# A change to a kernel

A Trainium2 kernel in raw Bass. Each change is traced through the code before it is run; then its result is given, and at the end why.

## The inputs

From the reference program:

~~~python
kernel_name = 'mk_xattn_ffn_d1_seqx_r8_6a6c9f'
~~~

The reference program's inputs, by name, type and shape:

~~~text
x: float32 [16, 256, 128]
ctx_1024: float32 [16, 1601, 128]
mask_BxS2_ik0: int32 [16, 1601]
L0_xattn_Wq: float32 [128, 128]
L0_xattn_bq: float32 [128]
L0_xattn_Wk: float32 [128, 128]
L0_xattn_bk: float32 [128]
L0_xattn_Wv: float32 [128, 128]
L0_xattn_bv: float32 [128]
L0_ffn_norm_scale: float32 [128]
L0_ffn_w_router: float32 [8, 128]
L0_ffn_w_up: float32 [8, 512, 128]
L0_ffn_w_down: float32 [8, 128, 256]
~~~

## The kernel

This version passes the check below. Parts that the changes do not touch are left out, as marked.

~~~python
from contextlib import ExitStack
import concourse.bass as bass
from concourse import mybir
F32 = mybir.dt.float32
F32R = mybir.dt.float32r
I32 = mybir.dt.int32
U32 = mybir.dt.uint32
ALU = mybir.AluOpType
ACT = mybir.ActivationFunctionType
AX = mybir.AxisListType
P = 128
LN_EPS = 1e-5
RMS_EPS = 1e-6
# ... lines 14 to 17 left out
def wait(eng, sem, value):
    if not isinstance(value, int) or value > 0:
        eng.wait_ge(sem, value)
def xattn_moe(nc, x, ctx_rows, ctx_cols, mask, wq_t, wk_t, wv, bq, bk, bv, norm_scale, w_router_t,
              w_up_t, w_down_t, out):
    B, SQ, D = x.shape
    SK = ctx_rows.shape[1]
    E, _, H2 = w_up_t.shape
    H = H2 // 2
    QT = SQ // P
    UNITS = B * QT
# ... lines 29 to 31 left out
    SKE = SCORE_CHUNKS * CW
    TOK = B * SQ
    KT = -(-SK // P)
# ... lines 35 to 39 left out
    PAIRS = B // 2
    RING = 4
    TOP_K = 2
# ... lines 43 to 45 left out
    GB = [TOP_K * n + E - 1 for n in GU]
# ... lines 47 to 50 left out
    W = D + 2
    KEPT = 8
    FILLS = 2 * E - 1
    XR = 12
    YR = 6
# ... lines 56 to 63 stand in the diff
    STORED_EARLY = SUMMED_EARLY // 2
    def group_of(u):
# ... lines 66 to 73 left out
    parts = nc.dram_tensor("parts", [TOP_K * TOK + GROUPS_D * FILLS * P, D], F32, kind="Internal").ap()
# ... lines 75 to 77 left out
    with st:
        def sb(name, shape, dt=F32):
            return st.enter_context(nc.sbuf_tensor(name, shape, dt))
        def sem(name):
            return st.enter_context(nc.semaphore(name))
        wqt_sb = sb("wqt_sb", [P, D])
        wqk_sb = sb("wqk_sb", [P, D])
        side_sb = sb("side_sb", [P, 3])
        wkt_sb = sb("wkt_sb", [P, D])
        wv_sb = sb("wv_sb", [P, D])
        wr_sb = sb("wr_sb", [P, E])
        wup_in = sb("wup_in", [P, H2])
        wup_high = sb("wup_high", [P, E, H2], F32R)
        wup_low = sb("wup_low", [P, E, H2], F32R)
        wdn_sb = sb("wdn_sb", [P, E, HC, D])
# ... lines 93 to 99 stand in the diff
        iota_i = sb("iota_i", [P, E], I32)
        iota_f = sb("iota_f", [P, E])
        x_in = sb("x_in", [P, 2, QT, D])
        xn1 = sb("xn1", [P, 2, QT, D])
        ctx_sb = sb("ctx_sb", [P, 2, KT, D])
# ... lines 105 to 107 left out
        mbias = sb("mbias", [P, 2, SKE])
# ... lines 109 to 122 left out
        smax = sb("smax", [P, RING])
        smax2 = sb("smax2", [P, RING])
        ebias = sb("ebias", [P, RING])
        esum = sb("esum", [P, RING])
        rsum = sb("rsum", [P, RING])
        o_t = sb("o_t", [P, 2, P])
        x1 = sb("x1", [P, RING, D])
# ... lines 130 to 142 stand in the diff
        sdiff = sb("sdiff", [P, 1])
        e2 = sb("e2", [P, 2, 1])
        den = sb("den", [P, 1])
        hot = sb("hot", [P, TOP_K, UNITS, E])
        both = sb("both", [P, UNITS, E], F32R)
        seen = sb("seen", [P, UNITS + GROUPS_D, E], F32R)
        kept = sb("kept", [P, KEPT, TOP_K, W])
        base_all = sb("base_all", [P, UNITS, D])
        place = sb("place", [P, TOP_K, UNITS], I32)
        spot_k = sb("spot_k", [P, TOP_K, 2, E])
        place_f = sb("place_f", [P, TOP_K, 2])
        ones = sb("ones", [P, P])
        before = sb("before", [P, P])
# ... lines 156 to 173 left out
        start_row = sb("start_row", [P, NB], I32)
# ... lines 175 to 181 stand in the diff
        ps = st.enter_context(nc.psum_tensor("ps", [P, 8, BANK], F32))
# ... lines 183 to 185 left out
        ps_misc = ps[:, 7, :]
        RANK = 384
        s_consts_qk = sem("query_key_consts_loaded")
        s_consts = sem("other_consts_loaded")
        s_wdn = sem("down_weights_loaded")
        s_wup = sem("up_weights_loaded")
        s_wup_high = sem("up_weights_high")
        s_wup_low = sem("up_weights_low")
# ... lines 194 to 205 left out
        s_scat = [sem(f"rows_scattered{j}") for j in range(KEPT)]
        s_fill = [sem(f"row_ends_filled{g}") for g in range(GROUPS_D)]
        s_got = [sem(f"parts_loaded{n}") for n in range(UNITS // CH)]
        s_pool = sem("pool_consts_set")
# ... lines 210 to 216 stand in the diff
        s_both = sem("choices_added")
# ... lines 218 to 226 left out
        s_rt = sem("rt_ready")
        s_logits = sem("logits_ready")
# ... lines 229 to 234 left out
        s_pt_act = sem("probs_t_by_act")
# ... lines 236 to 241 left out
        s_xt_low = sem("block_turned_low")
# ... lines 243 to 248 stand in the diff
        s_gth = sem("gt_high_copied")
        s_gtc = sem("gt_split")
        s_qbk = sem("qbk_copied")
        s_pt_dve = sem("probs_t_by_dve")
# ... lines 253 to 259 left out
        s_st2 = sem("ln2_stats")
# ... lines 261 to 272 stand in the diff
        s_w1 = sem("gate1_ready")
# ... lines 274 to 279 left out
        s_hot = sem("choices_marked")
# ... lines 281 to 286 left out
        def is_unit(u):
            return not isinstance(u, int) or 0 <= u < UNITS
# ... lines 289 to 301 stand in the diff
        @block.sync
        def _(sp):
            def load(i, j):
# ... lines 305 to 313 left out
                sp.dma_start(mbias[:, j, 0:SK], mbias_dram[b].partition_broadcast(P)).then_inc(s_mbias[j], 16)
                wait(sp, s_pv, QT * (b - 1))
                sp.dma_start(ctx_sb[:, j, 0:KT - 1],
                             ctx_rows[b][0:(KT - 1) * P].rearrange("(t p) d -> p t d", p=P)).then_inc(s_ctx[j], 16)
                sp.dma_start(ctx_sb[0:TAIL, j, KT - 1], ctx_rows[b][(KT - 1) * P:SK]).then_inc(s_ctx[j], 16)
            def load_expert(e):
                wait(sp, s_wup_low, e)
                sp.dma_start(wup_in[:].unsqueeze(1), w_up_t[bass.ds(e, 1)].rearrange("e d h -> d e h")).then_inc(s_wup, 16)
                sp.dma_start(wdn_sb[:, bass.ds(e, 1)],
                             w_down_t[bass.ds(e, 1)].rearrange("e (c p) d -> p e c d", p=P)).then_inc(s_wdn, 16)
            sp.dma_start(mask_i, mask).then_inc(s_mask, 16)
# ... lines 325 to 332 stand in the diff
            for b in range(2, B):
# ... lines 334 to 342 left out
            def fill_end(g, e):
# ... lines 344 to 347 left out
                sp.dma_start(rows_in[g][bass.ds(row, P)], filler[:, e]).then_inc(s_fill[g], 16)
            def load_block(m):
                g = block_group(m)
                k = (m - FIRST_BLOCK[g]) % CH
                if m == FIRST_BLOCK[g]:
                    sp.wait_ge(s_fill[g], 16 * (E + 1))
                    end = FIRST_UNIT[g] + GU[g]
                    for r in range(KEPT):
                        sp.wait_ge(s_scat[r], 16 * TOP_K * len(range(r, end, KEPT)))
# ... lines 357 to 361 left out
                sp.dma_start(blk_x[:, m % XR], rows_in[g][bass.ds(row, P)]).then_inc(s_blk[m % XR], 16)
            def load_parts(u, n):
# ... lines 364 to 367 left out
                if u == 0:
                    sp.wait_ge(s_exp, UNITS)
                    sp.wait_ge(s_pv, UNITS)
                wait(sp, s_final, -(-(u + n - ROOM) // CH))
                sp.dma_start(got[:, u % ROOM:u % ROOM + n], part_tiles[:, u:u + n]).then_inc(s_got[u // CH], 16)
            def store(n):
                sp.wait_ge(s_final, n + 1)
                us = slice(CH * n, CH * n + CH)
                sp.dma_start(out_tiles[:, CH * n // QT:CH * (n + 1) // QT],
                             base_all[:, us].rearrange("p (b t) d -> p b t d", t=QT)).then_inc(s_stored, 16)
# ... lines 378 to 395 left out
            sp.wait_ge(s_stored, 16 * UNITS // CH)
        N_CONSTS = 4 * 16
        @block.gpsimd
        def _(pool):
            def make_xb(i, j):
                b = 2 * i + j
                pool.wait_ge(s_x[j], 16 * (i + 1))
                wait(pool, s_base, QT * (b - 1))
                wait(pool, s_xn2, QT * (b - 1))
                for t in range(QT):
                    last = pool.tensor_tensor(x1[:, 2 * j + t], x_in[:, j, t], bv_rows[:], ALU.add)
                last.then_inc(s_xb, 1)
            def rstd_of_x(i, j):
                pool.wait_ge(s_ve1, 2 * i + j + 1)
                wait(pool, s_xn1, 2 * i + j)
# ... lines 411 to 421 stand in the diff
                    make_xb(i + 1, 0)
                if k == 1 and is_unit(u):
                    make_xb(i, 1)
# ... lines 425 to 433 stand in the diff
                us = slice(2 * b, 2 * b + 2)
                pool.wait_ge(s_hot, 2 * b + 2)
                pool.tensor_tensor(both[:, us], hot[:, 0, us], hot[:, 1, us], ALU.add).then_inc(s_both, 1)
                pool.wait_ge(s_both, b + 1)
                for n in range(2):
                    wait(pool, s_seen, 2 * b + n)
                    pool.tensor_tensor(seen[:, at + n + 1], seen[:, at + n].bitcast(F32), both[:, 2 * b + n].bitcast(F32),
                                       ALU.add).then_inc(s_seen, 1)
            def name_fillers(g):
                if g > 0:
                    pool.wait_ge(s_fill[g - 1], 16 * (E + 1))
                pool.iota(filler[:, :, D].bitcast(I32), pattern=[[P, FILLS]], base=TOP_K * TOK + g * FILLS * P,
# ... lines 446 to 452 stand in the diff
                u, c = n // TOP_K, n % TOP_K
                b, g = u // 2, group_of(u)
                if n % (2 * TOP_K) == 0:
# ... lines 456 to 458 left out
                pool.indirect_dma_start(rows_in[g], bass.IndirectOffsetOnAxis(ap=place[:, c, u:u + 1], axis=0),
                                        kept[:, u % KEPT, c], None).then_inc(s_scat[u % KEPT], 16)
            for part in (ctxt_high, ctxt_low):
                pool.memset(part[:, :, SK:SKE].bitcast(F32), 0.0).then_inc(s_pad, 1)
# ... lines 463 to 468 stand in the diff
                               pattern=[[-1, P]], channel_multiplier=1).then_inc(s_ident, 1)
            pool.tensor_copy(iota_f[:], iota_i[:]).then_inc(s_iota, 1)
# ... lines 471 to 473 left out
            pool.memset(ones[:], 1.0).then_inc(s_tables, 1)
# ... lines 475 to 485 left out
            pool.tensor_copy(ones_r[:], ones[:]).then_inc(s_tables, 1)
# ... lines 487 to 491 left out
            pool.wait_ge(s_consts, N_CONSTS)
            make_xb(0, 0)
            def slot(u):
                slot_first(u // 4, u % 4)
                b = (u - 6) // 2
                turn = range(4 * b + 2 * (u % 2), 4 * b + 2 * (u % 2) + 2) if u >= 6 else ()
                if turn:
                    scatter(turn[0])
                slot_second(u // 4, u % 4)
                if turn:
                    scatter(turn[1])
                if u % 2 == 0 and 4 <= u:
                    count_batch((u - 4) // 2)
                if u % 2 == 1 and 5 <= u:
                    name_results((u - 5) // 2)
            def send_result(m):
# ... lines 508 to 521 stand in the diff
                if m == LAST_RANK:
                    for n in range(2 * TOP_K):
                        scatter(TOP_K * (UNITS - 2) + n)
                if m == LAST_RANK + 2:
# ... lines 526 to 528 left out
        def _(act):
            act.wait_ge(s_pool, 3)
            act.activation(warm[:], minus_half[:, 0:1], ACT.Exp)
            act.wait_ge(s_mrows, 1)
            act.dma_start(mbias_dram, mbias_rows).then_inc(s_mstore, 16)
            act.wait_ge(s_consts_qk, N_CONSTS)
            def prep_xt(i, j):
                b = 2 * i + j
# ... lines 537 to 542 stand in the diff
                wait(act, s_turned, GROUPS * (u - 1))
                wait(act, s_rsum, u - 3)
                act.activation(probs[:, k % 2], scores[:, 0:SK], ACT.Exp, bias=ebias[:, k:k + 1], scale=SCALE,
                               accum_out=esum[:, k:k + 1]).then_inc(s_exp, 1)
            def slot(i, k):
# ... lines 548 to 563 stand in the diff
                        act.wait_ge(s_turned, GROUPS * u + g + 1)
                        act.activation(probs_t[:, g * BANK:(g + 1) * BANK], ps_turn[:, g % 2],
                                       ACT.Copy).then_inc(s_pt_act, 1)
                    if prep and g == 0:
                        prep_xt(*nxt)
                if is_unit(u + 1):
                    exp_unit(*((i, k + 1) if k < 3 else (i + 1, 0)))
                if is_unit(u):
                    act.wait_ge(s_pv, u + 1)
                    wait(act, s_attn, u - 1)
                    act.activation(o_t[:, k % 2], ps_o[:, 0:P], ACT.Copy).then_inc(s_ot, 1)
                if is_unit(u - 2):
                    act.wait_ge(s_sd, u - 1)
                    wait(act, s_gates, u - 3)
                    act.activation(e2[:, (k - 2) % 2], sdiff[:], ACT.Exp).then_inc(s_e2, 1)
                if k == 1 and is_unit(u):
                    split_up_weights(i)
            def split_ctxt(i, j):
                b = 2 * i + j
                act.wait_ge(s_ctxt, 16 * (b + 1))
                wait(act, s_scores, QT * (b - 1))
# ... lines 585 to 591 stand in the diff
            split_ctxt(0, 1)
            def block_xt(m):
                act.wait_ge(s_bxt, m + 1)
                wait(act, s_up, m - 1)
                act.activation(xt_high[:, m % 2], ps[:, 0, 0:P], ACT.Copy).then_inc(s_xt_high, 1)
            def step(m):
                if is_block(m + 1):
                    block_xt(m + 1)
                if is_block(m):
                    act.wait_ge(s_up, m + 1)
                    wait(act, s_sg, m - 1)
                    act.activation(th[:, m % 2], ps[:, 2 + m % 2, H:H2], ACT.Tanh, scale=0.5).then_inc(s_th, 1)
                if is_block(m - 2):
                    act.wait_ge(s_ht, m - 1)
                    wait(act, s_down, m - 3)
                    act.activation(hid_t[:, m % 2], ps[:, 4 + m % 2, 0:HC * P], ACT.Copy).then_inc(s_htc, 1)
                if is_block(m - 3):
# ... lines 609 to 611 left out
                    act.activation(blk_y[:, n % YR], ps[:, (1, 6)[m % 2], 0:D], ACT.Copy,
                                   scale=blk_x[:, n % XR, D + 1:D + 2]).then_inc(s_y2, 1)
            run(act, slot, lambda: block_xt(0), step)
        @block.vector
        def _(dve):
            def take_waits(n):
                dve.memset(spare[:, n:n + 1], 0.0)
            def ln1_stats(i, j):
                dve.wait_ge(s_x[j], 16 * (i + 1))
                for t in range(QT):
                    last = dve.bn_stats(st1[:, t], x_in[:, j, t])
                last.then_inc(s_st1, 1)
            def ln1_moments(i, j):
                dve.wait_ge(s_st1, 2 * i + j + 1)
                take_waits(0)
                for t in range(QT):
                    last = dve.bn_aggr(mv1[:, t], st1[:, t])
                last.then_inc(s_mv1, 1)
            def ln1_var(i, j):
                dve.wait_ge(s_mv1, 2 * i + j + 1)
                dve.tensor_scalar(ve1[:], mv1[:, :, 1], LN_EPS, None, ALU.add).then_inc(s_ve1, 1)
            def ln1_norm(i, j):
# ... lines 634 to 636 left out
                for t in range(QT):
                    last = dve.tensor_scalar(xn1[:, j, t], x_in[:, j, t], mv1[:, t, 0:1], rstd1[:, t:t + 1],
                                             ALU.subtract, ALU.mult)
                last.then_inc(s_xn1, 1)
            def prep_gt(i, j):
# ... lines 642 to 648 left out
                dve.scalar_tensor_tensor(gt_low[:, j], ps_misc[:, 0:SQ], side_sb[:, 0:1], gt_high[:, j].bitcast(F32),
                                         ALU.add, ALU.subtract).then_inc(s_gtc, 1)
# ... lines 651 to 661 left out
            def bias_sum(i, k):
# ... lines 663 to 666 left out
                dve.tensor_scalar(smax2[:, k:k + 1], smax[:, k:k + 1], qbk[:, j, k % 2:k % 2 + 1], -SCALE, ALU.add,
                                  ALU.mult).then_inc(s_max2, 1)
            def bias(i, k):
                u = 4 * i + k
                dve.wait_ge(s_max2, u + 1)
                dve.scalar_tensor_tensor(ebias[:, k:k + 1], qbk[:, k // 2, k % 2:k % 2 + 1], SCALE, smax2[:, k:k + 1],
                                         ALU.mult, ALU.add).then_inc(s_ebias, 1)
# ... lines 674 to 678 left out
            def post(i, kk):
                u = 4 * i + kk
                r = kk % RING
# ... lines 682 to 684 left out
                dve.scalar_tensor_tensor(x1[:, r], ps_o[:, 0:D], rsum[:, r:r + 1], x1[:, r], ALU.mult,
                                         ALU.add).then_inc(s_x1, 1)
            def ln2_stats(i, kk):
                u = 4 * i + kk
                dve.wait_ge(s_x1, u + 1)
# ... lines 690 to 734 stand in the diff
            def gates_sum(i, kk):
                dve.wait_ge(s_e2, 4 * i + kk + 1)
                dve.tensor_scalar(den[:], e2[:, kk % 2], 1.0, None, ALU.add).then_inc(s_den, 1)
# ... lines 738 to 750 stand in the diff
                w = unit_gates(i, kk)
                dve.tensor_tensor(w[:, 1:2], w[:, 0:1], e2[:, kk % 2], ALU.mult).then_inc(s_gates, 1)
            def split_ctxt(i, j):
# ... lines 754 to 756 left out
                dve.tensor_tensor(ctxt_low[:, j, 0:SK], ctxt_in[:], ctxt_high[:, j, 0:SK].bitcast(F32),
# ... lines 758 to 765 stand in the diff
                wait(dve, s_pv, u)
                dve.tensor_copy(probs_t[0:TAIL, (KT - 1) * P:KT * P],
                                ps_turn[0:TAIL, (GROUPS - 1) % 2, 0:P]).then_inc(s_pt_dve, 1)
            def slot(i, k):
# ... lines 770 to 773 left out
                ln1 = k % 2 == 1 and is_unit(u + 3)
                ahead = (i + 1, k // 2)
                if prep:
                    split_ctxt(*nxt)
                if k == 3 and is_unit(u):
                    split_up_weights(i)
                if not prep and is_unit(u - 3):
                    gates_sum(i, k - 3)
                if ln1:
# ... lines 783 to 792 left out
                    ln1_var(*ahead)
# ... lines 794 to 808 stand in the diff
                    best_difference(i, k - 2)
# ... lines 810 to 819 left out
                if is_unit(u - 1):
# ... lines 821 to 828 stand in the diff
                    best_number(i, k - 2)
                if ln1:
                    ln1_norm(*ahead)
                if prep:
# ... lines 833 to 841 stand in the diff
                    if u == 2 * TABLED[0]:
# ... lines 843 to 848 left out
            dve.tensor_scalar(mbias_rows, mask_i, 0, MASKED, ALU.is_equal, ALU.mult).then_inc(s_mrows, 1)
# ... lines 850 to 856 left out
            dve.tensor_copy(wqk_sb[:], ps_misc[:, 0:D])
            dve.tensor_copy(side_sb[:], ps_misc[:, D:D + 3]).then_inc(s_wqkc, 1)
# ... lines 859 to 863 left out
            bias_sum(0, 0)
# ... lines 865 to 870 stand in the diff
                instruction.then_inc(s_plan, 1)
                dve.wait_ge(s_plan, planned[0])
            TABLED = [FIRST_UNIT[g] // 2 + GU[g] // 2 + 2 for g in range(GROUPS_D)]
            def find_places(b):
# ... lines 875 to 877 left out
                if 2 * b + 2 == FIRST_UNIT[g] + GU[g]:
                    then(dve.tensor_copy(ends_f[:, g], ps_misc[:, RANK + 2 * E:RANK + 3 * E]))
                spots = ps_misc[:, RANK:RANK + 2 * E].rearrange("p (u e) -> p u e", u=2)
                dve.tensor_tensor(spot_k[:], hot[:, :, us], spots.unsqueeze(1).broadcast_to([P, TOP_K, 2, E]),
                                  ALU.mult).then_inc(s_spot, 1)
                dve.wait_ge(s_spot, b + 1)
                dve.tensor_reduce(place_f[:], spot_k[:], AX.X, ALU.add).then_inc(s_summed, 1)
# ... lines 885 to 901 left out
            def table_starts(g):
# ... lines 903 to 905 left out
                dve.scalar_tensor_tensor(start_row[:, FIRST_BLOCK[g]:FIRST_BLOCK[g] + GB[g]], count_f[:, 0:GB[g]], float(P),
                                         start_f[:, 0:GB[g]], ALU.mult, ALU.add).then_inc(s_owner, 1)
# ... lines 908 to 949 left out
        def _(pe):
# ... lines 951 to 953 left out
            def prep_xt(i, j, routed):
# ... lines 955 to 958 left out
                for t in range(QT):
                    last = pe.transpose(ps_misc[:, t * P:(t + 1) * P], xn1[:, j, t], ident[:])
                last.then_inc(s_xt, 1)
            def prep_gt(i, j):
# ... lines 963 to 965 left out
                for t in range(QT):
                    last = pe.matmul(ps_misc[:, SQ + t:SQ + t + 1], xt_sb[:, t * P:(t + 1) * P], side_sb[:, 1:2],
                                     start=True, stop=True)
                last.then_inc(s_gt, 1)
            def score(i, k):
# ... lines 971 to 975 left out
                for c in range(SCORE_CHUNKS):
                    products = ((gt_high, ctxt_high), (gt_high, ctxt_low), (gt_low, ctxt_high))
                    for m, (queries, keys) in enumerate(products):
                        last = pe.matmul(ps_scores[:, c], queries[:, j, (k % 2) * P:(k % 2 + 1) * P],
                                         keys[:, j, c * CW:(c + 1) * CW], start=m == 0, stop=m == len(products) - 1)
                last.then_inc(s_scores, 1)
            def turn(i, k, g):
# ... lines 983 to 985 left out
                if g < 2:
                    wait(pe, *((s_pt_act, 3 * u) if g == 0 else (s_pt_dve, u)))
                else:
                    pe.wait_ge(s_pt_act, 3 * u + g - 1)
                for t in range(4 * g, min(4 * g + 4, KT)):
                    n = batch_part(t)
                    last = pe.transpose(ps_turn[0:n, g % 2, (t - 4 * g) * P:(t - 4 * g + 1) * P],
                                        probs[:, k % 2, t * P:t * P + n], ident[:])
                last.then_inc(s_turned, 1)
            def times_ctx(i, k, g):
# ... lines 996 to 1000 left out
                if g < GROUPS - 1:
                    pe.wait_ge(s_pt_act, 3 * u + g + 1)
                else:
                    pe.wait_ge(s_pt_dve, u + 1)
                for t in range(4 * g, min(4 * g + 4, KT)):
                    n = batch_part(t)
                    last = pe.matmul(ps_o[:, 0:P], ctx_sb[0:n, j, t], probs_t[0:n, t * P:(t + 1) * P],
                                     start=t == 0, stop=t == KT - 1)
                if g == GROUPS - 1:
                    last.then_inc(s_pv, 1)
            def route(i, kk):
                pe.wait_ge(s_rtc, 4 * i + kk + 1)
                pe.matmul(ps_misc[:, 0:E], xnt[:, kk % 2], wr_sb[:], start=True, stop=True).then_inc(s_logits, 1)
            def slot(i, k):
                u = 4 * i + k
                nxt = (i, k // 2 + 1) if k < 2 else (i + 1, 0)
                prep = k % 2 == 0 and is_unit(u + 2)
                if is_unit(u + 1):
                    score(*((i, k + 1) if k < 3 else (i + 1, 0)))
                if is_unit(u - 2):
                    pe.wait_ge(s_xn2, u - 1)
                    wait(pe, s_lg, u - 2)
                    if k % 2 == 0:
# ... lines 1024 to 1030 stand in the diff
                if is_unit(u):
                    turn(i, k, 0)
                if is_unit(u - 2):
                    route(i, k - 2)
                if is_unit(u):
                    turn(i, k, 1)
                if prep:
                    prep_xt(*nxt, u - 1)
                if is_unit(u):
                    times_ctx(i, k, 0)
                if is_unit(u):
                    turn(i, k, 2)
                    times_ctx(i, k, 1)
                if u % 2 == 1 and u >= 5:
                    rank_batch((u - 5) // 2)
                if prep:
                    prep_gt(*nxt)
                if is_unit(u):
                    turn(i, k, 3)
                    times_ctx(i, k, 2)
                    times_ctx(i, k, 3)
            pe.matmul(ps_misc[:, 0:D], wqt_sb[:], wkt_sb[:], start=True, stop=True)
            pe.matmul(ps_misc[:, D:D + 1], wkt_sb[:], bq_col[:], start=True, stop=True)
            pe.matmul(ps_misc[:, D + 1:D + 2], wqt_sb[:], bk_col[:], start=True, stop=True)
            pe.matmul(ps_misc[:, D + 2:D + 3], bq_col[:].broadcast_to([P, P]), bk_col[:], start=True,
                      stop=True).then_inc(s_wqk, 1)
            pe.wait_ge(s_wqkc, 1)
            prep_xt(0, 0, 0)
# ... lines 1059 to 1064 stand in the diff
                if b == 0:
                    pe.wait_ge(s_tables, 14)
                pe.wait_ge(s_seen, 2 * b + 2)
                pe.wait_ge(s_lg, min(2 * b + 4, UNITS))
                spots = ps_misc[:, RANK:RANK + 2 * E]
                pe.matmul(spots, before_r[:], both[:, 2 * b:2 * b + 2].rearrange("p u e -> p (u e)"), start=True, stop=False)
                last = pe.matmul(spots, ones_r[:], seen[:, at:at + 2].rearrange("p u e -> p (u e)"), start=False, stop=True)
                if 2 * b + 2 == FIRST_UNIT[g] + GU[g]:
                    last = pe.matmul(ps_misc[:, RANK + 2 * E:RANK + 3 * E], ones_r[:], seen[:, at + 2], start=True, stop=True)
                last.then_inc(s_rank, 1)
            def turn_block(m):
                pe.wait_ge(s_blk[m % XR], 16 * (m // XR + 1))
                wait(pe, s_xt_low, m)
                pe.transpose(ps[:, 0, 0:P], blk_x[:, m % XR, 0:D], ident[:]).then_inc(s_bxt, 1)
# ... lines 1079 to 1085 left out
            def step(m):
# ... lines 1087 to 1090 left out
                if is_block(m):
# ... lines 1092 to 1094 left out
                    products = ((xt_high, wup_high), (xt_high, wup_low), (xt_low, wup_high))
                    for n, (rows, weights) in enumerate(products):
                        last = pe.matmul(ps[:, 2 + m % 2], rows[:, m % 2],
                                         weights[:, bass.ds(e, 1)].rearrange("p a h -> p (a h)"), start=n == 0,
                                         stop=n == len(products) - 1)
                    last.then_inc(s_up, 1)
                    if m % CH == CH - 1 and is_block(m + 1):
# ... lines 1102 to 1107 stand in the diff
                    last.then_inc(s_ht, 1)
                if is_block(m - 3):
                    e = expert(m - 3)
                    pe.wait_ge(s_htc, m - 2)
                    if m - 3 == 1:
                        pe.wait_ge(s_x1, UNITS)
                    wait(pe, s_y2, m - 4)
                    for c in range(HC):
                        last = pe.matmul(ps[:, (1, 6)[m % 2], 0:D], hid_t[:, (m - 3) % 2, c * P:(c + 1) * P],
                                         wdn_sb[:, bass.ds(e, 1), c].rearrange("p a d -> p (a d)"),
                                         start=c == 0, stop=c == HC - 1)
                    last.then_inc(s_down, 1)
                if m == LAST_RANK:
                    rank_batch(B - 1)
            def before_steps():
# ... lines 1123 to 1130 stand in the diff
            run(pe, slot, before_steps, step)
def kernel(x, ctx_1024, mask_BxS2_ik0, L0_xattn_Wq, L0_xattn_bq, L0_xattn_Wk, L0_xattn_bk, L0_xattn_Wv,
           L0_xattn_bv, L0_ffn_norm_scale, L0_ffn_w_router, L0_ffn_w_up, L0_ffn_w_down):
    import numpy as np
    import concourse.bacc as bacc
    from concourse.bass_utils import run_bass_kernel_spmd
    def turned(a, *axes):
        return np.ascontiguousarray(np.asarray(a).transpose(*axes))
    arrays = {
        "x": np.ascontiguousarray(x),
        "ctx_rows": np.ascontiguousarray(ctx_1024),
        "ctx_cols": turned(ctx_1024, 0, 2, 1),
        "mask": np.ascontiguousarray(mask_BxS2_ik0),
        "wq_t": turned(L0_xattn_Wq, 1, 0),
        "wk_t": turned(L0_xattn_Wk, 1, 0),
        "wv": np.ascontiguousarray(L0_xattn_Wv),
# ... lines 1147 to 1153 stand in the diff
    }
    nc = bacc.Bacc("TRN2", target_bir_lowering=False, num_devices=1)
# ... lines 1156 to 1160 left out
~~~

## The check

Each version is built for the chip and then run in the instruction-level simulator with its race detector on. The run must end, and the outputs must be finite and agree with the reference within bounds. A version can fail by a data race, a semaphore race, a deadlock, NaN or inf, wrong values, a read of memory that it has not written, or a refusal by the build. The simulator fills memory that was never written with NaN and refuses most reads of bytes that still belong to an earlier tile.

## Change 1, to the kernel above

~~~diff
--- before.py
+++ after.py
@@ -56,8 +56,8 @@
     ROOM = 24
     CH = 4
     assert E == PAIRS and GU[0] % 4 == 0 and GU[1] % 4 == 0 and GU[0] <= ROOM and GU[1] <= ROOM
-    LATE_SLOTS = [1, 4, 7]
-    LAST_RANK = 10
+    LATE_SLOTS = [0, 2, 5, 8]
+    LAST_RANK = 11
     FILL_LOAD = 28
     SUM_STEP = GB[0] + 10
     SUMMED_EARLY = 6
@@ -93,7 +93,8 @@
         bq_col = sb("bq_col", [P, 1])
         bk_col = sb("bk_col", [P, 1])
         bv_rows = sb("bv_rows", [P, D])
-        norm_rows = sb("norm_rows", [P, D])
+        norm_col = sb("norm_col", [P, 1])
+        wr_in = sb("wr_in", [P, E])
         ident = sb("ident", [P, P])
         spare = sb("spare", [P, 8])
         minus_half = sb("minus_half", [P, 2])
@@ -130,13 +131,14 @@
         st2 = sb("st2", [P, 6])
         mv2 = sb("mv2", [P, 2])
         ve2 = sb("ve2", [P, 2])
-        rstd2 = sb("rstd2", [P, 2])
-        y = sb("y", [P, 2, D])
-        xc = sb("xc", [P, D])
+        ve_mul = sb("ve_mul", [P, 2])
+        ve_add = sb("ve_add", [P, 2])
+        minus_mean = sb("minus_mean", [P, 1])
+        rstd2 = sb("rstd2", [P, 2, 2])
+        shift2 = sb("shift2", [P, 2, 2])
+        scale2 = sb("scale2", [P, 2, 1])
         warm = sb("warm", [P, 1])
-        xn2 = sb("xn2", [P, 2, D])
         xnt = sb("xnt", [P, 2, P])
-        logits = sb("logits", [P, E])
         top = sb("top", [P, 8])
         top_i = sb("top_i", [P, 8], U32)
         top_f = sb("top_f", [P, 2, 2])
@@ -175,7 +177,7 @@
         blk_x = sb("blk_x", [P, XR, W])
         xt_high = sb("xt_high", [P, 2, P], F32R)
         xt_low = sb("xt_low", [P, 2, P], F32R)
-        inner = ctx_sb[:].rearrange("p a t d -> p (a t d)")[:, 0:4 * 2 * H].rearrange("p (s j h) -> p s j h", s=4, j=2)
+        inner = mbias[:].rearrange("p a n -> p (a n)")[:, YR * D:YR * D + 4 * 2 * H].rearrange("p (s j h) -> p s j h", s=4, j=2)
         th, sg, hid, hid_t = inner[:, 0], inner[:, 1], inner[:, 2], inner[:, 3]
         blk_y = mbias[:].rearrange("p a n -> p (a n)")[:, 0:YR * D].rearrange("p (j d) -> p j d", j=YR)
         got = attention[:, 0:ROOM * TOP_K * D].rearrange("p (u c d) -> p u c d", u=ROOM, c=TOP_K)
@@ -210,7 +212,6 @@
         s_ident = sem("ident_ready")
         s_xb = sem("x_plus_bv_ready")
         s_base = sem("base_ready")
-        s_keep = sem("xn2_kept")
         s_pad = sem("ctxt_pad_set")
         s_tables = sem("dispatch_tables_set")
         s_filler = sem("filler_set")
@@ -243,6 +244,8 @@
         s_htc = sem("hidden_turned_copied")
         s_th = sem("tanh_ready")
         s_iota = sem("iota_ready")
+        s_moment_consts = sem("moment_consts_set")
+        s_wr = sem("router_weights_scaled")
         s_max = sem("max_done")
         s_max2 = sem("max2_done")
         s_ebias = sem("ebias_ready")
@@ -261,12 +264,12 @@
         s_mv2 = sem("ln2_moments")
         s_ve2 = sem("ln2_var_eps")
         s_rs2 = sem("ln2_rstd")
-        s_y = sem("y_ready")
-        s_xc = sem("xc_ready")
+        s_coef = sem("ln2_coefficients_ready")
+        s_mm = sem("minus_mean_ready")
+        s_mvused = sem("ln2_moments_used")
         s_xn2 = sem("xn2_ready")
-        s_lg = sem("logits_copied")
+        s_lg = sem("logits_read")
         s_top = sem("top_ready")
-        s_topi = sem("top_index_ready")
         s_sd = sem("sdiff_ready")
         s_topf = sem("top_f_ready")
         s_den = sem("den_ready")
@@ -289,13 +292,14 @@
         def is_block(m):
             return not isinstance(m, int) or 0 <= m < NB
         def run(eng, slot, before_steps, step):
-            for u in range(UNITS):
+            for u in range(UNITS - 1):
                 slot(u // 4, u % 4)
             before_steps()
             for m in range(NB + 3):
                 step(m)
                 if m in LATE_SLOTS:
-                    slot(PAIRS, LATE_SLOTS.index(m))
+                    u = UNITS - 1 + LATE_SLOTS.index(m)
+                    slot(u // 4, u % 4)
         def sent(eng, m):
             if m >= 0:
                 eng.wait_ge(s_sent[m % XR], 16 * (m // XR + 1))
@@ -325,8 +329,8 @@
             for dst, src in ((wqt_sb[:], wq_t), (wkt_sb[:], wk_t), (bq_col[:], bq), (bk_col[:], bk)):
                 sp.dma_start(dst, src).then_inc(s_consts_qk, 16)
             load(0, 0)
-            for dst, src in ((wv_sb[:], wv), (wr_sb[:], w_router_t), (bv_rows[:], bv.partition_broadcast(P)),
-                             (norm_rows[:], norm_scale.partition_broadcast(P))):
+            for dst, src in ((wv_sb[:], wv), (wr_in[:], w_router_t), (bv_rows[:], bv.partition_broadcast(P)),
+                             (norm_col[:], norm_scale)):
                 sp.dma_start(dst, src).then_inc(s_consts, 16)
             load(0, 1)
             load_expert(0)
@@ -411,11 +415,6 @@
                 pool.tensor_tensor(rstd1[:], ve1[:], minus_half[:], ALU.pow).then_inc(s_rs1, 1)
             def slot_first(i, k):
                 u = 4 * i + k
-                if is_unit(u - 2):
-                    pool.wait_ge(s_y, u - 1)
-                    pool.tensor_tensor(base_all[:, bass.ds(u - 2, 1)],
-                                       x1[:, (k - 2) % 4:(k - 2) % 4 + 1], y[:, (k - 2) % 2:(k - 2) % 2 + 1],
-                                       ALU.add).then_inc(s_base, 1)
                 if k % 2 == 1 and is_unit(u + 3):
                     rstd_of_x(i + 1, k // 2)
                 if k == 3 and is_unit(u + 1):
@@ -425,9 +424,15 @@
             def slot_second(i, k):
                 u = 4 * i + k
                 if is_unit(u - 1):
+                    j = (k - 1) % 2
                     pool.wait_ge(s_ve2, u)
-                    wait(pool, s_xn2, u - 1)
-                    pool.tensor_tensor(rstd2[:], ve2[:], minus_half[:], ALU.pow).then_inc(s_rs2, 1)
+                    wait(pool, s_xn2, u - 2)
+                    wait(pool, s_base, u - 2)
+                    pool.tensor_tensor(rstd2[:, j], ve2[:], minus_half[:], ALU.pow).then_inc(s_rs2, 1)
+                    pool.wait_ge(s_rs2, u)
+                    pool.wait_ge(s_mm, u)
+                    pool.tensor_tensor(shift2[:, j], rstd2[:, j], minus_mean[:].broadcast_to([P, 2]), ALU.mult)
+                    pool.tensor_tensor(scale2[:, j], rstd2[:, j, 0:1], ones[:, 0:1], ALU.add).then_inc(s_coef, 1)
             def count_batch(b):
                 g = group_of(2 * b)
                 at = 2 * b + g
@@ -446,7 +451,7 @@
                           channel_multiplier=1).then_inc(s_filler, 1)
             def name_results(b):
                 r = 2 * b % KEPT
-                pool.wait_ge(s_keep, 2 * b + 2)
+                pool.wait_ge(s_xn2, 2 * b + 2)
                 pool.iota(kept[:, r:r + 2, :, D].bitcast(I32), pattern=[[TOP_K, 2], [1, TOP_K]], base=2 * b * TOP_K,
                           channel_multiplier=TOP_K * UNITS).then_inc(s_ids, 1)
             def scatter(n):
@@ -463,6 +468,10 @@
             pool.memset(mbias[:, :, SK:SKE], PADDED).then_inc(s_pad, 1)
             pool.memset(ident[:], 0.0).then_inc(s_pool, 1)
             pool.memset(minus_half[:], -0.5).then_inc(s_pool, 1)
+            pool.memset(ve_mul[:, 0:1], 1.0).then_inc(s_moment_consts, 1)
+            pool.memset(ve_mul[:, 1:2], 1.0 + RMS_EPS).then_inc(s_moment_consts, 1)
+            pool.memset(ve_add[:, 0:1], LN_EPS).then_inc(s_moment_consts, 1)
+            pool.memset(ve_add[:, 1:2], RMS_EPS * LN_EPS).then_inc(s_moment_consts, 1)
             pool.iota(iota_i[:], pattern=[[1, E]], base=0, channel_multiplier=0).then_inc(s_pool, 1)
             pool.wait_ge(s_pool, 3)
             pool.affine_select(out=ident[:], in_=ident[:], compare_op=ALU.not_equal, fill=1.0, base=0,
@@ -508,14 +517,15 @@
                 pool.wait_ge(s_y2, m + 1)
                 pool.indirect_dma_start(parts, bass.IndirectOffsetOnAxis(ap=blk_x[:, m % XR, D:D + 1].bitcast(I32), axis=0),
                                         blk_y[:, m % YR], None).then_inc(s_sent[m % XR], 16)
-            for u in range(UNITS):
+            for u in range(UNITS - 1):
                 slot(u)
+            for u, m in enumerate(LATE_SLOTS):
+                if m < 3:
+                    slot(UNITS - 1 + u)
             for m in range(NB):
                 if m + 3 in LATE_SLOTS:
-                    slot(UNITS + LATE_SLOTS.index(m + 3))
-                if m == 0 and LATE_SLOTS[0] < 3:
-                    slot(UNITS)
-                if m + 2 == LATE_SLOTS[2]:
+                    slot(UNITS - 1 + LATE_SLOTS.index(m + 3))
+                if m + 2 == LATE_SLOTS[3]:
                     name_results(B - 1)
                     for n in range(2):
                         scatter(TOP_K * (UNITS - 3) + n)
@@ -537,6 +547,15 @@
                 act.wait_ge(s_xt, b + 1)
                 wait(act, s_gt, b)
                 act.activation(xt_sb[:], ps_misc[:, 0:SQ], ACT.Copy).then_inc(s_xtc, 1)
+            def norm_unit(u):
+                act.wait_ge(s_coef, u + 1)
+                if u >= KEPT:
+                    act.wait_ge(s_scat[u % KEPT], 16 * TOP_K * (u // KEPT))
+                act.activation(kept[:, u % KEPT, :, 0:D], x1[:, u % RING:u % RING + 1].broadcast_to([P, TOP_K, D]),
+                               ACT.Identity, bias=shift2[:, u % 2, 1:2], scale=rstd2[:, u % 2, 1:2]).then_inc(s_xn2, 1)
+            def add_skip(u):
+                act.activation(base_all[:, u], x1[:, u % RING], ACT.Identity, bias=shift2[:, u % 2, 0:1],
+                               scale=scale2[:, u % 2]).then_inc(s_base, 1)
             def exp_unit(i, k):
                 u = 4 * i + k
                 act.wait_ge(s_ebias, u + 1)
@@ -548,16 +567,15 @@
                 u = 4 * i + k
                 nxt = (i, k // 2 + 1) if k < 2 else (i + 1, 0)
                 prep = k % 2 == 0 and is_unit(u + 2)
+                if is_unit(u - 2):
+                    norm_unit(u - 2)
                 if k % 2 == 1 and is_unit(u + 3):
                     split_ctxt(i + 1, k // 2)
                 if is_unit(u - 2):
                     act.wait_ge(s_rt, u - 1)
                     wait(act, s_logits, u - 3)
                     act.activation(xnt[:, k % 2], ps_misc[:, 0:P], ACT.Copy).then_inc(s_rtc, 1)
-                    if u - 2 >= KEPT:
-                        act.wait_ge(s_scat[(u - 2) % KEPT], 16 * TOP_K * ((u - 2) // KEPT))
-                    act.activation(kept[:, (u - 2) % KEPT, :, 0:D], xn2[:, k % 2:k % 2 + 1].broadcast_to([P, TOP_K, D]),
-                                   ACT.Copy).then_inc(s_keep, 1)
+                    add_skip(u - 2)
                 wait(act, s_pv, min(u, UNITS) if isinstance(u, int) else u)
                 for g in range(GROUPS - 1):
                     if is_unit(u):
@@ -585,7 +603,10 @@
                 act.activation(ctxt_high[:, j, 0:SK], ctxt_in[:], ACT.Copy).then_inc(s_ctxt_high, 1)
             def split_up_weights(e):
                 act.wait_ge(s_wup, 16 * (e + 1))
-                act.activation(wup_high[:, bass.ds(e, 1)], wup_in[:].unsqueeze(1), ACT.Copy).then_inc(s_wup_high, 1)
+                if e == 0:
+                    act.wait_ge(s_consts, N_CONSTS)
+                act.activation(wup_high[:, bass.ds(e, 1)], wup_in[:].unsqueeze(1), ACT.Copy,
+                               scale=norm_col[:]).then_inc(s_wup_high, 1)
             prep_xt(0, 0)
             split_ctxt(0, 0)
             exp_unit(0, 0)
@@ -690,45 +711,30 @@
                 dve.bn_stats(st2[:], x1[:, kk % RING]).then_inc(s_st2, 1)
             def ln2_moments(i, kk):
                 dve.wait_ge(s_st2, 4 * i + kk + 1)
+                wait(dve, s_mm, 4 * i + kk)
                 take_waits(2)
                 dve.bn_aggr(mv2[:], st2[:]).then_inc(s_mv2, 1)
             def ln2_var(i, kk):
-                dve.wait_ge(s_mv2, 4 * i + kk + 1)
-                dve.tensor_scalar(ve2[:, 0:1], mv2[:, 1:2], LN_EPS, None, ALU.add)
-                dve.tensor_scalar(ve2[:, 1:2], mv2[:, 1:2], 1.0 + RMS_EPS, RMS_EPS * LN_EPS, ALU.mult,
-                                  ALU.add).then_inc(s_ve2, 1)
-            def ln2_centre(i, kk):
-                dve.scalar_tensor_tensor(xc[:], x1[:, kk % RING], mv2[:, 0:1], norm_rows[:], ALU.subtract,
-                                         ALU.mult).then_inc(s_xc, 1)
-            def ln2_norm(i, kk):
                 u = 4 * i + kk
-                dve.wait_ge(s_rs2, u + 1)
-                wait(dve, s_base, u - 1)
-                dve.tensor_scalar(y[:, kk % 2], x1[:, kk % RING], mv2[:, 0:1], rstd2[:, 0:1], ALU.subtract,
-                                  ALU.mult).then_inc(s_y, 1)
-            def rms_norm(i, kk):
-                u = 4 * i + kk
-                dve.wait_ge(s_xc, u + 1)
-                wait(dve, s_rt, u - 1)
-                wait(dve, s_keep, u - 1)
-                dve.tensor_scalar(xn2[:, kk % 2], xc[:], rstd2[:, 1:2], None, ALU.mult).then_inc(s_xn2, 1)
-            def take_logits(i, kk):
-                u = 4 * i + kk
-                dve.wait_ge(s_logits, u + 1)
-                dve.tensor_copy(logits[:], ps_misc[:, 0:E]).then_inc(s_lg, 1)
+                dve.wait_ge(s_mv2, u + 1)
+                if u == 0:
+                    dve.wait_ge(s_moment_consts, 4)
+                dve.scalar_tensor_tensor(ve2[:], ve_mul[:], mv2[:, 1:2], ve_add[:], ALU.mult, ALU.add).then_inc(s_ve2, 1)
+                wait(dve, s_coef, u)
+                dve.tensor_scalar(minus_mean[:], mv2[:, 0:1], -1.0, None, ALU.mult).then_inc(s_mm, 1)
             def best(i, kk):
-                dve.wait_ge(s_lg, 4 * i + kk + 1)
+                dve.wait_ge(s_logits, 4 * i + kk + 1)
                 take_waits(3)
-                dve.max(top[:], logits[:]).then_inc(s_top, 1)
+                dve.max(top[:], ps_misc[:, 0:E]).then_inc(s_top, 1)
             def best_index(i, kk):
                 dve.wait_ge(s_top, 4 * i + kk + 1)
                 take_waits(4)
-                dve.max_index(top_i[:], top[:], logits[:]).then_inc(s_topi, 1)
+                dve.max_index(top_i[:], top[:], ps_misc[:, 0:E]).then_inc(s_lg, 1)
             def best_difference(i, kk):
                 wait(dve, s_e2, 4 * i + kk)
                 dve.tensor_tensor(sdiff[:], top[:, 1:2], top[:, 0:1], ALU.subtract).then_inc(s_sd, 1)
             def best_number(i, kk):
-                dve.wait_ge(s_topi, 4 * i + kk + 1)
+                dve.wait_ge(s_lg, 4 * i + kk + 1)
                 dve.tensor_copy(top_f[:, kk % 2], top_i[:, 0:2]).then_inc(s_topf, 1)
             def unit_gates(i, kk):
                 return kept[:, (4 * i + kk) % KEPT, :, D + 1]
@@ -738,13 +744,11 @@
             def gates_hot(i, kk):
                 u = 4 * i + kk
                 dve.wait_ge(s_topf, u + 1)
-                for c in range(TOP_K):
-                    last = dve.tensor_scalar(hot[:, c, bass.ds(u, 1)].rearrange("p a e -> p (a e)"), iota_f[:],
-                                             top_f[:, kk % 2, c:c + 1], None, ALU.is_equal)
-                last.then_inc(s_hot, 1)
+                dve.tensor_tensor(hot[:, :, u], iota_f[:].unsqueeze(1).broadcast_to([P, TOP_K, E]),
+                                  top_f[:, kk % 2].unsqueeze(2).broadcast_to([P, TOP_K, E]), ALU.is_equal).then_inc(s_hot, 1)
             def gates_first(i, kk):
                 dve.wait_ge(s_den, 4 * i + kk + 1)
-                dve.wait_ge(s_keep, 4 * i + kk + 1)
+                dve.wait_ge(s_xn2, 4 * i + kk + 1)
                 dve.reciprocal(unit_gates(i, kk)[:, 0:1], den[:]).then_inc(s_w1, 1)
             def gates_second(i, kk):
                 dve.wait_ge(s_w1, 4 * i + kk + 1)
@@ -758,8 +762,8 @@
                                   ALU.subtract).then_inc(s_ctxt_low, 1)
             def split_up_weights(e):
                 dve.wait_ge(s_wup_high, e + 1)
-                dve.tensor_tensor(wup_low[:, bass.ds(e, 1)], wup_in[:].unsqueeze(1), wup_high[:, bass.ds(e, 1)].bitcast(F32),
-                                  ALU.subtract).then_inc(s_wup_low, 1)
+                dve.scalar_tensor_tensor(wup_low[:, bass.ds(e, 1)], wup_in[:].unsqueeze(1), norm_col[:],
+                                         wup_high[:, bass.ds(e, 1)].bitcast(F32), ALU.mult, ALU.subtract).then_inc(s_wup_low, 1)
             def last_probs_t(i, k):
                 u = 4 * i + k
                 dve.wait_ge(s_turned, GROUPS * (u + 1))
@@ -794,15 +798,12 @@
                 if is_unit(u - 1):
                     post(i, k - 1)
                 if is_unit(u - 2):
-                    take_logits(i, k - 2)
+                    best(i, k - 2)
+                    best_index(i, k - 2)
                 if is_unit(u + 1):
                     maximum(*following)
-                if is_unit(u - 2):
-                    best(i, k - 2)
                 if is_unit(u + 1):
                     bias_sum(*following)
-                if is_unit(u - 2):
-                    best_index(i, k - 2)
                 if is_unit(u + 1):
                     bias(*following)
                 if is_unit(u - 2):
@@ -821,8 +822,6 @@
                     ln2_var(i, k - 1)
                 if prep and is_unit(u - 3):
                     gates_first(i, k - 3)
-                if is_unit(u - 1):
-                    ln2_centre(i, k - 1)
                 if prep and is_unit(u - 3):
                     gates_second(i, k - 3)
                 if is_unit(u - 2):
@@ -833,9 +832,6 @@
                     prep_gt(*nxt)
                 if is_unit(u) and prep:
                     last_probs_t(i, k)
-                if is_unit(u - 1):
-                    ln2_norm(i, k - 1)
-                    rms_norm(i, k - 1)
                 if u % 2 == 1 and u >= 5:
                     find_places((u - 5) // 2)
                 if u >= 2 * TABLED[0]:
@@ -865,6 +861,7 @@
             bias(0, 0)
             ln1(0, 1)
             dve.wait_ge(s_consts, N_CONSTS)
+            dve.tensor_scalar(wr_sb[:], wr_in[:], norm_col[:], None, ALU.mult).then_inc(s_wr, 1)
             planned = [0]
             def then(instruction):
                 planned[0] += 1
@@ -1024,7 +1021,7 @@
                         wait(pe, s_spot, (u - 4) // 2)
                     if k % 2 == 1 and is_unit(u + 1):
                         pe.wait_ge(s_gtc, (2 * i + k // 2 + 2))
-                    pe.transpose(ps_misc[:, 0:P], xn2[:, (k - 2) % 2], ident[:]).then_inc(s_rt, 1)
+                    pe.transpose(ps_misc[:, 0:P], kept[:, (u - 2) % KEPT, 0, 0:D], ident[:]).then_inc(s_rt, 1)
                 if is_unit(u - 1):
                     pe.wait_ge(s_ot, u)
                     pe.matmul(ps_o[:, 0:D], o_t[:, (k - 1) % 2], wv_sb[:], start=True, stop=True).then_inc(s_attn, 1)
@@ -1059,6 +1056,7 @@
             prep_gt(0, 0)
             score(0, 0)
             pe.wait_ge(s_consts, N_CONSTS)
+            pe.wait_ge(s_wr, 1)
             def rank_batch(b):
                 g = group_of(2 * b)
                 at = 2 * b + g
@@ -1102,6 +1100,9 @@
                         load_owners(m + 1)
                 if is_block(m - 2):
                     pe.wait_ge(s_h, m - 1)
+                    if m == 2:
+                        pe.wait_ge(s_pt_dve, UNITS)
+                        pe.wait_ge(s_pt_act, 3 * UNITS)
                     wait(pe, s_htc, m - 3)
                     for c in range(HC):
                         last = pe.transpose(ps[:, 4 + m % 2, c * P:(c + 1) * P], hid[:, m % 2, c * P:(c + 1) * P], ident[:])
@@ -1123,8 +1124,6 @@
                 pe.wait_ge(s_wdn, 16 * E)
                 pe.wait_ge(s_wup_low, E)
                 pe.wait_ge(s_max, UNITS)
-                pe.wait_ge(s_pt_dve, UNITS)
-                pe.wait_ge(s_pt_act, 3 * UNITS)
                 pe.wait_ge(s_owner, 1)
                 load_owners(0)
                 turn_block(0)
@@ -1147,7 +1146,7 @@
         "bq": np.asarray(L0_xattn_bq).reshape(-1, 1),
         "bk": np.asarray(L0_xattn_bk).reshape(-1, 1),
         "bv": np.ascontiguousarray(L0_xattn_bv),
-        "norm_scale": np.ascontiguousarray(L0_ffn_norm_scale),
+        "norm_scale": np.asarray(L0_ffn_norm_scale).reshape(-1, 1),
         "w_router_t": turned(L0_ffn_w_router, 1, 0),
         "w_up_t": turned(L0_ffn_w_up, 0, 2, 1),
         "w_down_t": turned(L0_ffn_w_down, 0, 2, 1),
~~~

### Trace

1. Hunks in order.
- LATE_SLOTS becomes [0, 2, 5, 8] and LAST_RANK 11.
- norm_rows goes; norm_col [P,1] and wr_in [P,E] come.
- y, xc, xn2 and logits go; ve_mul, ve_add, minus_mean, shift2, scale2 and a wider rstd2 come.
- inner moves from ctx_sb into mbias, after blk_y.
- s_keep, s_y, s_xc and s_topi go; s_moment_consts, s_wr, s_coef, s_mm and s_mvused come.
- run() does slots 0..UNITS-2, then before_steps, then the steps, with slots UNITS-1..UNITS+2 after steps 0, 2, 5, 8.
- SP loads wr_in and norm_col.
- Pool computes coefficients instead of base, and its slot schedule changes.
- ACT gains norm_unit and add_skip, and scales wup_high by norm_col.
- DVE gets a new ln2_var, max and max_index straight from PSUM bank 7, one broadcast compare for hot, a scaled wup_low, and the wr_sb product.
- PE transposes from kept and waits for s_wr. Its s_pt_dve and s_pt_act waits move from before_steps to step 2.
- The host reshapes norm_scale.

2. Arithmetic of the norm. Base was x1 + (x1-mean)*rstd. Now it is x1*(rstd+1) + (-mean*rstd), with `scale2` and `shift2[:, j, 0:1]`. These are equal. The RMS copy is x1*r - mean*r, and norm_scale moves onto the D rows of wr_sb and wup, where D is the partition axis of both. Both wup_high and wup_low use the scaled weight. ve2 column 1 is (1+RMS_EPS)*var + RMS_EPS*LN_EPS, as before. The values hold.

3. Are the small buffers protected? rstd2, shift2 and scale2 have two slots. Pool for unit v=u-1 waits s_xn2 >= u-2 and s_base >= u-2, so unit v-2 has been consumed. minus_mean is rewritten after `wait(dve, s_coef, u)`. mv2 is rewritten after `wait(dve, s_mm, ...)`. ve2 is rewritten without a direct wait on s_rs2. However, in slot u `best(i, k-2)` waits s_logits for unit u-2, which follows xnt, the transpose, s_xn2, s_coef and s_rs2 of that unit. The write for unit u-1 therefore comes after Pool's read for unit u-2. This chain closes it.

4. New operands. `dve.max` and `max_index` each take one PSUM input. A VectorE instruction may take one tensor from PSUM, and top is in SBUF. Pool touches only SBUF. ACT reads bias and scale as [P,1] columns. wr_sb is written by DVE after s_consts, and PE waits `s_wr` 1 before routing. ve_mul and ve_add are covered by s_moment_consts 4, with four increments.

5. kept. ACT writes columns 0..D-1 after the s_scat wait for reuse. PE reads kept in `pe.transpose` after `pe.wait_ge(s_xn2, u - 1)`. The next overwrite, eight units later, waits for scatters whose places derive from the logits of that same transpose. No gap appears.

6. Schedule numbers. The old late call was `slot(PAIRS, ...)` for the first slot past the units, so UNITS = 4*PAIRS, and the assert gives E == PAIRS. Unit UNITS-1 is therefore i = E-1, k = 3. That slot now runs after before_steps and step(0) on every engine using run().

7. What does PE need in before_steps? The diff together with the printed `def before_steps():` shows the whole body: `pe.wait_ge(s_wdn, 16 * E)`, `pe.wait_ge(s_wup_low, E)`, `pe.wait_ge(s_max, UNITS)`, s_owner, load_owners(0), turn_block(0). s_max for the last unit is produced by `maximum(*following)` in DVE slot UNITS-2, which is met.

8. Who brings s_wup_low to E? `split_up_weights(e)` on DVE increments it by one per expert. The printed call in DVE's slot is `if k == 3 and is_unit(u): split_up_weights(i)`. Calls for i = 0..E-1 fall in slots 3, 7, ..., UNITS-1. With E = 8 for illustration they are slots 3 to 31. After slot UNITS-2 the count is E-1, and only slot UNITS-1 brings the E-th. ACT's half is at k == 1, slot UNITS-3, so s_wup_high does reach E. SP's load_expert(e) waits s_wup_low e, consistent with one increment per pair. The DVE call is in no hunk.

9. Can DVE reach slot UNITS-1 while PE sits in before_steps? PE has not issued turn_block(0), so s_bxt stays 0. ACT runs `run(act, slot, lambda: block_xt(0), step)`: block_xt(0) waits `s_bxt` 1, so ACT is held too and s_xt_high stays 0. DVE's own before_steps and step lines are left out. The low half of block 0 is a remainder against xt_high, which PE needs for the `(xt_low, wup_high)` product in step(0). Under run() the DVE work feeding that product comes before its slot UNITS-1, and it depends on bank 0 being filled by turn_block(0).

10. Does the unseen DVE order rescue it? Suppose DVE did the low half only after slot UNITS-1. That slot must copy the tail of probs_t for unit UNITS-1, waiting s_turned >= GROUPS*UNITS. PE makes those turns in its slot UNITS-1, after step(0), and step(0) needs xt_low of block 0. DVE would then wait on PE and PE on DVE. So both orders close a cycle. In the first, PE waits s_wup_low E, DVE waits for block 0's copy, ACT waits s_bxt, and PE holds turn_block(0).

11. Was this closed before? The old run() did all UNITS slots first, so the E-th split preceded before_steps. The moved s_pt_dve and s_pt_act waits were handled for the new order; the s_wup_low wait was not.

12. Those removed waits also gave the order exp of unit UNITS-1 before turn_block(0). That exp reads `scores` on ACT, while PE writes bank 0. The remaining s_max UNITS covers DVE's read only, and the printed lines show no s_exp wait in before_steps. The scores bank mapping is left out, so a race is a possible second fault, but it sits behind the blocked wait.

13. inner in mbias: each element is last read by the DVE maximum, which s_max UNITS covers. hid_t and blk_y do not overlap, since inner starts at YR*D. For bank 4+m%2, the new waits at m == 2 cover the last turns' readers, because slot UNITS-1 precedes step 1 in program order.

14. Weighing. The cycle in steps 7 to 10 holds on every schedule and comes before the possible bank-0 overlap. The forecast is that execution halts with PE at s_wup_low = E-1, waiting for E: a deadlock.

Verdict before the run: it deadlocks (chance of passing: 6 in 100).

### Result

The version deadlocked.

~~~text
DeadlockException: Deadlock detected!
simulate(): machine quiescent with 15 timeline(s) still parked — deadlock:
  Core 0: DVE waits for ACT, ACT waits for PE, PE waits for DVE.
  Core 0: DVE is stuck at I-5876 (TensorTensor, kernel.py:908): block_turned_high (Sem192) is 0 and must be >= 1. ACT I-2993 (Activation, kernel.py:617) would add 1, but ACT is stuck at it; 
~~~

## Trying a fix

Steps 8 to 10 found it: PE waits for `s_wup_low` E, so block_turned_high stays 0 and DVE's wait for 1 at kernel.py:908 never ends; ACT's entry is cut. The E-th split must precede slot UNITS-1. Likely `ps_o` reuse needs ordering too, and step 12's possible exp overlap gets a wait.

~~~diff
--- before.py
+++ after.py
@@ -780,5 +780,5 @@
                 if prep:
                     split_ctxt(*nxt)
-                if k == 3 and is_unit(u):
+                if k == 2 and is_unit(u):
                     split_up_weights(i)
                 if not prep and is_unit(u - 3):
@@ -1111,5 +1111,5 @@
                     e = expert(m - 3)
                     pe.wait_ge(s_htc, m - 2)
-                    if m - 3 == 1:
+                    if m - 3 == 0:
                         pe.wait_ge(s_x1, UNITS)
                     wait(pe, s_y2, m - 4)
@@ -1125,4 +1125,5 @@
                 pe.wait_ge(s_wup_low, E)
                 pe.wait_ge(s_max, UNITS)
+                pe.wait_ge(s_exp, UNITS)
                 pe.wait_ge(s_owner, 1)
                 load_owners(0)
~~~

DVE's E-th split now falls in slot UNITS-2, after ACT's half in slot UNITS-3, so PE can leave `before_steps`. The last exp is also in ACT slot UNITS-2, so its new wait closes no cycle. `s_x1` reaches UNITS in DVE slot UNITS, before step 3, so the earlier wait is likely safe. Remaining risks are the left-out DVE steps and the SP order of expert loads, and another bank overlap that the halt hid. Chance of passing: 77 in 100.

The patched version passed the check.

The run confirms that the deadlock is cured, though not on a chip, where the patch was not run. The printed part of the message says only that PE waits for DVE; that the semaphore is `s_wup_low` comes from the code. No hunk was tested alone, but the second hunk moves a wait earlier and the third adds one, and neither can end a deadlock, so the moved split is what ended it. Step 12 and the try guessed at a left-out bank map for the `s_exp` and `s_x1` waits, so neither fault is shown. The patch may add order: every expert's split moves a slot earlier, and PE gives up overlapping block 0 with the last exp. `s_mvused` has no printed use and could go.

## Why change 1 failed

The rule comes from the code: an engine must not wait for an increment that its producer issues only after work that needs the waiting engine's own later instructions. Before the change, run() finished all UNITS slots ahead of before_steps, so the last `split_up_weights(i)` already stood before that wait. A chip would hang too, since each engine has its own instruction stream and synchronizes through semaphores (not run).

The trace in hindsight. Steps 7 to 9 decided it and hold. Steps 9 and 10 reasoned about left-out DVE block lines; the message settles that DVE stops in the first of the two orders. Step 12's overlap of exp with the bank 0 write rested on an unprinted bank map. The patched version orders the two, so its pass does not show whether the fault existed. Step 13 relied on the left-out body of maximum. The trace did not examine PE's `pe.wait_ge(s_x1, UNITS)`, which the patched version moves from step 4 to step 3, where bank 6 is first written by the down products. Whether the failing version had a fault there is not shown either, since the run stopped earlier.

To carry over. When a software-pipeline slot is moved behind a block of setup waits, list each semaphore total those waits demand and find the slot that issues its last increment on every producing engine, including calls the diff leaves alone.
